# Attention, layer norms, top-8 expert routing and gated expert FFN

A Trainium2 kernel in raw Bass, and a series of changes to it. Each change is traced through the code, then its result is given.

The kernel handles 4096 tokens as 32 tiles of 128: a software-pipelined `frame` loop, with a front, a current and a rear tile, computes attention, the norms, the router logits and the top-8 choice, and the gpsimd engine scatters rows with their weights into an HBM `table`. After the counts per expert are known, a second loop of 144 steps gathers two 128-row tiles per step, runs the gated expert matmuls and adds the results into four HBM accumulators, which are summed at the end. Each engine runs its own instruction stream, and named semaphores order them: a producer raises one with `then_inc`, and a consumer waits for a count derived from the tile or step number. `run_frames` unrolls the first and last frames and puts the middle ones in a hardware loop. `settle` adds 1 to a semaphore of its engine's own at chosen points.

## The inputs

The reference program's inputs, by name, type and shape:

~~~text
x: float32 [64, 64, 256]
ctx_512: float32 [64, 64, 64]
L0_ffn_gate_w: float32 [256, 32]
L0_ffn_w_gate: float32 [32, 256, 96]
L0_ffn_w_up: float32 [32, 256, 96]
L0_ffn_w_down: float32 [32, 96, 256]
~~~

## The kernel

This version passes the check below. Parts that the changes do not touch are left out, as marked.

~~~python
from contextlib import ExitStack
import numpy as np
import concourse.bass as bass
from concourse import mybir
F32 = mybir.dt.float32
F32R = mybir.dt.float32r
BF16 = mybir.dt.bfloat16
I32 = mybir.dt.int32
U32 = mybir.dt.uint32
ALU = mybir.AluOpType
ACT = mybir.ActivationFunctionType
AX = mybir.AxisListType
P = 128
B, S, E = 64, 64, 256
KV, G, D = 8, 4, 8
T = B * S
NT = T // P
NX, K, I = 32, 8, 96
CAP = 2 * (T * K // NX)
REGION = T + P
NULL = NX * REGION
ROW = E + NX + 1
NB = -(-(T * K // P + NX) // 8) * 8
NS = NB // 2
KEY0 = 1 << 18
EPS = 1e-5
SCALE = float(D) ** -0.5
NACC = 4
VC = D + 1
WG = 4
CONST_COLS = {}
# ... lines 32 to 36 left out
NCONST = _at
NCH = NB // P + 1
def constants():
# ... lines 40 to 50 left out
    c[:, CONST_COLS["ones"]] = 1.0
    return c
class Step:
    def __init__(self, q, r, ring):
        self.q, self.r, self.ring = q, r, ring
    def at(self, d):
        return Step(self.q + (self.r + d) // self.ring, (self.r + d) % self.ring, self.ring)
    @property
    def n(self):
        return self.q * self.ring + self.r
    def within(self, count):
        return not isinstance(self.q, int) or 0 <= self.n < count
def run_frames(eng, frame, ring, first, loop_from, loop_to, last):
    for n in range(first, loop_from):
        frame(Step(n // ring, n % ring, ring))
    with eng.Fori(loop_from // ring, loop_to // ring) as i:
        for k in range(ring):
            frame(Step(i, k, ring))
    for n in range(loop_to, last + 1):
        frame(Step(n // ring, n % ring, ring))
def wait(eng, sem, value):
    if not isinstance(value, int) or value > 0:
        eng.wait_ge(sem, value)
def at_most(value, most):
    return min(value, most) if isinstance(value, int) else value
def settle(eng, turns):
    eng.sem_inc(turns, 1)
def build(nc, x, ctx_in, gate_w, w_gate, w_up, w_down, const, out):
    xf = x.rearrange("b s e -> (b s) e")
    cf = ctx_in.rearrange("b s e -> (b s) e")
    outf = out.rearrange("b s e -> (b s) e")
    table = nc.dram_tensor("table", (NULL + P, ROW), F32, kind="Internal").ap()
    acc = [nc.dram_tensor(f"acc{i}", (T + P, E), F32, kind="Internal").ap() for i in range(NACC)]
    with ExitStack() as stack:
        def sem(name):
            return stack.enter_context(nc.semaphore(name))
        def sems(name, n):
            return [sem(f"{name}{i}") for i in range(n)]
        def allocate(where):
            def sb(name, shape, dt=F32):
                return where.enter_context(nc.sbuf_tensor(name, shape, dt))
            return sb
        sb = allocate(stack)
        con = sb("con", [P, NCONST])
        tri_b = sb("tri_b", [P, P], BF16)
        ones_b = sb("ones_b", [P, P], BF16)
# ... lines 97 to 103 left out
        def cc(name):
            return con[:, CONST_COLS[name]]
        ident = cc("ident")
        phase_a = ExitStack()
# ... lines 108 to 131 left out
        x2_t = sb("x2_t", [P, 2, P])
        top = sb("top", [P, 8])
        neg_top = sb("neg_top", [P, 1])
        logits = sb("logits", [P, NX])
        ex = sb("ex", [P, NX])
        without = sb("without", [P, NX])
        mask = sb("mask", [P, NX], BF16)
        chosen = sb("chosen", [P, NX])
        w_sum = sb("w_sum", [P, 1])
# ... lines 141 to 173 left out
        CR = 4
        part = [[sb(f"part{i}_{a}", [P, CR * E]) for a in range(NACC)] for i in range(2)]
        phase_c.close()
        psum = stack.enter_context(nc.psum_tensor("psum", [P, 8, 512], F32))
        def bank(n, k=1):
            return psum[:, n:n + k, :].rearrange("p k c -> p (k c)")
        scores_p = [bank(0, 2), bank(2, 2)]
        sub_t_p = bank(4, 2)
        turn_p = bank(6)
        out_p = bank(7)[:, 0:KV * G * VC].rearrange("p (h c) -> p h c", c=VC)
        logits_p = turn_p[:, 0:NX]
        before_p = turn_p[:, 0:NX]
        tile_p = turn_p[:, NX:2 * NX]
        x_t_p = [bank(0), bank(1)]
        gu_p = [bank(2), bank(3)]
        h_t_p = bank(4)
        y_p = [bank(5), bank(6)]
        def key_view(jj, low):
            return k_parts[:, :, jj, low, :].rearrange("t jp (x d) -> t jp x d", d=D)
        def key_source(k, jj):
            return (ctx_t[k][:, 32 * jj:32 * jj + 32].rearrange("t (jp d) -> t jp d", d=D).unsqueeze(2)
                    .broadcast_to([P, 4, 4, D]))
        def query_source(jj):
            return (q_n[:, P * jj:P * jj + P].rearrange("t (n f) -> t n f", f=16).unsqueeze(2)
                    .broadcast_to([P, 8, 2, 16]))
        pool_turns = sem("pool_turns")
        dve_turns = sem("dve_turns")
        pe_turns = sem("pe_turns")
        consts_in = sem("consts_in")
        consts_made = sem("consts_made")
        ones_made = sem("ones_made")
        pool_ready = sem("pool_ready")
        stage_in = sems("stage_in", 2)
        stage_hi = sem("stage_hi")
        stage_lo = sem("stage_lo")
        x_q_in = sems("x_q_in", 2)
        x_r_in = sems("x_r_in", 2)
        ctx_in_s = sems("ctx_in_s", 2)
        ctx_v_in = sems("ctx_v_in", 2)
        x1_out = sems("x1_out", 2)
        zero_out = sem("zero_out")
        null_out = sem("null_out")
        k_hi = sem("k_hi")
        k_lo = sem("k_lo")
        k_turned = sem("k_turned")
        k_masked = sem("k_masked")
        v_copied = sem("v_copied")
# ... lines 221 to 235 left out
        x1_made = sem("x1_made")
        q_normed = sem("q_normed")
        q_hi = sem("q_hi")
        q_lo = sem("q_lo")
# ... lines 240 to 246 left out
        logits_made = sem("logits_made")
        logits_copied = sem("logits_copied")
        top_made = sem("top_made")
        neg_made = sem("neg_made")
        ex_made = sem("ex_made")
        without_made = sem("without_made")
        mask_made = sem("mask_made")
        chosen_made = sem("chosen_made")
        w_inv_made = sem("w_inv_made")
# ... lines 256 to 287 left out
        NGRP = NX // WG
        block = stack.enter_context(nc.Block())
        @block.sync
        def _(sp):
            sp.dma_start(con[:, :], const).then_inc(consts_in, 16)
            sp.dma_start(gw[:, :, :], gate_w.rearrange("(c p) e -> p c e", p=P)).then_inc(consts_in, 16)
            def load_gate_up(g):
                wait(sp, stage_lo, g - 1)
                for c in range(2):
                    for k, w in enumerate((w_gate, w_up)):
                        sp.dma_start(stage[g % 2][:, c, :, k * I:(k + 1) * I],
                                     w[WG * g:WG * g + WG, c * P:(c + 1) * P, :].rearrange("e p i -> p e i")
                                     ).then_inc(stage_in[g % 2], 16)
            def load_front(t):
                k = t.r
                wait(sp, q_normed, t.n - 1)
                sp.dma_start(x_q[k][:, :], xf[bass.ds(t.n * P, P), :]).then_inc(x_q_in[k], 16)
                wait(sp, k_lo, t.n - 1)
                sp.dma_start(ctx_t[k][:, :], cf[bass.ds(t.n * P, P), :]).then_inc(ctx_in_s[k], 16)
                wait(sp, v_copied, t.n - 1)
                for g in range(2):
                    sp.dma_start(ctx_v[k][S * g:S * g + S, :, :],
                                 cf[bass.ds(t.n * P, P), :].rearrange("(b t) f -> t b f", b=2)
                                 ).then_inc(ctx_v_in[k], 16)
            def frame(t):
                if t.at(2).within(NT):
                    load_front(t.at(2))
                if t.within(NT):
                    wait(sp, x1_made, t.n - 1)
                    sp.dma_start(x_r[t.r][:, :], xf[bass.ds(t.n * P, P), :]).then_inc(x_r_in[t.r], 16)
                if t.at(-1).within(NT):
                    u = t.at(-1)
                    wait(sp, x1_made, u.n + 1)
                    sp.dma_start(acc[0][bass.ds(u.n * P, P), :], x1[u.r][:, :]).then_inc(x1_out[u.r], 16)
# ... lines 322 to 334 left out
            def load_down(g):
                wait(sp, stage_lo, NGRP + g - 1)
                sp.dma_start(stage[g % 2][0:I, :, :, :].rearrange("i c e w -> i (c e w)")[:, 0:WG * E]
                             .rearrange("i (e h) -> i e h", h=E),
                             w_down[WG * g:WG * g + WG, :, :].rearrange("e i h -> i e h")
                             ).then_inc(stage_in[g % 2], 16)
# ... lines 341 to 353 left out
            def load_rows(s):
                wait(sp, x_turned, s.n - 1)
                wait(sp, tokens_made, s.n - 1)
                for i in range(2):
                    at = sp.value_load(tile_rows[0:1, bass.ds(s.n * 2 + i, 1)], min_val=0, max_val=NULL)
                    sp.dma_start(rows[s.r % 2][:, i, :], table[bass.ds(at, P), :]).then_inc(rows_in[s.r % 2], 16)
            run_frames(sp, load_rows, 4, 0, 4, NS, NS - 1)
            for a in range(NACC):
                wait(sp, added[a], 16 * NB // NACC)
            wait(sp, zero_out, 16 * (3 * (NACC - 1) + 1))
            chunks = [[a_[0:T, :].rearrange("(p r) e -> p (r e)", p=P)[:, n * CR * E:(n + 1) * CR * E] for a_ in acc]
                      for n in range(T // P // CR)]
            final = [outf.rearrange("(p r) e -> p (r e)", p=P)[:, n * CR * E:(n + 1) * CR * E]
                     for n in range(T // P // CR)]
            for n in range(len(chunks) + 1):
                if n < len(chunks):
                    wait(sp, out_done[n % 2], 16 * (n // 2))
                    for a in range(NACC):
                        sp.dma_start(part[n % 2][a][:, :], chunks[n][a]).then_inc(part_in[n % 2], 16)
                if n >= 1:
                    wait(sp, summed, n)
                    sp.dma_start(final[n - 1], part[(n - 1) % 2][0][:, :]).then_inc(out_done[(n - 1) % 2], 16)
            for k in range(2):
                wait(sp, out_done[k], 16 * len(chunks) // 2)
        @block.gpsimd
        def _(pool):
            turns = pool_turns
            pool.memset(zeros[:, :], 0.0).then_inc(pool_ready, 1)
            pool.memset(half[:, :], -0.5).then_inc(pool_ready, 1)
            wait(pool, consts_made, 7)
            pool.memset(pad_row[:, 0:ROW - 1], 0.0).then_inc(pool_ready, 1)
            wait(pool, pool_ready, 3)
            def frame(t):
                if t.within(NT + 1) or t.at(1).within(NT):
                    lo = 0 if t.at(-1).within(NT) else 1
                    hi = 2 if t.at(1).within(NT) else 1
                    if lo < hi:
                        wait(pool, var_made, t.n + 2)
                        wait(pool, shift_made, t.n + 1)
                        wait(pool, row_normed, t.n - 1)
                        wait(pool, q_normed, at_most(t.n + 1, NT))
                        pool.tensor_tensor(rstd[:, lo:hi], var_eps[:, lo:hi], half[:, lo:hi],
                                           ALU.pow).then_inc(rstd_made, 1)
                if t.at(-2).within(NT):
                    u = t.at(-2)
                    wait(pool, slots_made, u.n + 1)
                    wait(pool, row_weighted, u.n + 1)
                    wait(pool, row_named, u.n + 1)
                    wait(pool, row_normed, u.n + 1)
                    settle(pool, turns)
                    for k in range(K):
                        pool.indirect_dma_start(out=table[:, :],
                                                out_offset=bass.IndirectOffsetOnAxis(ap=slot[u.r][:, k:k + 1], axis=0),
                                                in_=row[u.r][:, :], in_offset=None).then_inc(sent[u.r], 16)
            run_frames(pool, frame, 2, -1, 2, 30, NT + 1)
            wait(pool, zero_out, 16 * (3 * (NACC - 1) + 1))
            for k in range(2):
                wait(pool, x1_out[k], 16 * (NT // 2))
            def add(s):
                for i in range(2):
                    a = (2 * s.r + i) % NACC
                    wait(pool, added[a], 16 * (s.q * 2 + s.r // 2))
                    wait(pool, y_copied, s.n + 1)
                    settle(pool, turns)
                    pool.indirect_dma_start(out=acc[a][:, :],
                                            out_offset=bass.IndirectOffsetOnAxis(ap=tokens[s.r][:, i:i + 1], axis=0),
                                            in_=y[s.r][:, i, :], in_offset=None,
                                            compute_op=ALU.add).then_inc(added[a], 16)
            run_frames(pool, add, 4, 0, 4, NS, NS - 1)
        @block.scalar
        def _(act):
            for g in range(NGRP):
                wait(act, stage_in[g % 2], 64 * (g // 2 + 1))
                wide = slice(WG * 2 * I * g, WG * 2 * I * (g + 1))
                act.copy(w_gu[0][:, :, wide],
                         stage[g % 2][:, :, :, :].rearrange("p c e w -> p c (e w)")).then_inc(stage_hi, 1)
            wait(act, consts_in, 32)
            wait(act, ones_made, 6)
            def frame(t):
                front, rear = t.at(1), t.at(-1)
                if front.within(NT):
                    k = front.r
                    wait(act, ctx_in_s[k], 16 * (front.q + 1))
# ... lines 437 to 455 left out
                def probabilities(u):
                    wait(act, sub_turned[u], t.n + 1)
                    wait(act, attended[u], t.n)
                    act.activation(probs[u][:, :, :].rearrange("p x s -> p (x s)"), sub_t_p,
                                   ACT.Exp, scale=SCALE).then_inc(probs_made[u], 1)
# ... lines 461 to 468 left out
                if front.within(NT):
# ... lines 470 to 472 left out
                    act.activation(q_n[:, :], x_q[k][:, :], ACT.Identity, bias=shift[:, 1:2],
                                   scale=rstd[:, 1:2]).then_inc(q_normed, 1)
                    wait(act, q_normed, front.n + 1)
                    for u in range(2):
                        wait(act, q_turned[u], front.n)
# ... lines 478 to 480 left out
                if rear.within(NT):
# ... lines 482 to 485 left out
                    wait(act, chosen_made, rear.n)
                    act.activation(ex[:, :], logits[:, :], ACT.Exp, bias=neg_top[:, 0:1]).then_inc(ex_made, 1)
                if t.within(NT):
                    probabilities(1)
# ... lines 490 to 514 left out
                if s.within(NS):
                    wait(act, gu_made, s.n + 1)
                    wait(act, inner_made, s.n - 1)
                    act.activation(gated[s.r % 2][:, :, :],
                                   gu_p[s.r % 2][:, 0:4 * I].rearrange("p (i w) -> p i w", i=2)[:, :, 0:I],
                                   ACT.Silu).then_inc(gated_made, 1)
                if h.within(NS):
                    wait(act, h_turned, h.n + 1)
                    wait(act, y_made, h.n - 1)
                    act.copy(h_t[0][h.r % 2][:, :, :].rearrange("i k t -> i (k t)"),
                             h_t_p[0:I, 0:2 * P]).then_inc(h_hi, 1)
                if b.within(NS):
                    wait(act, y_made, b.n + 1)
                    for i in range(2):
                        wait(act, added[(2 * b.r + i) % NACC], 16 * (b.q * 2 + b.r // 2 - 1))
                    act.copy(y[b.r][:, :, :].rearrange("p i e -> p (i e)"), y_p[b.r % 2]).then_inc(y_copied, 1)
            run_frames(act, frame_b, 4, -1, 4, NS - 4, NS + 1)
        @block.vector
        def _(dve):
            turns = dve_turns
            wait(dve, consts_in, 32)
            dve.tensor_copy(tri_b[:, :], cc("tri")).then_inc(consts_made, 1)
            dve.tensor_copy(ones_b[:, :], cc("ones")).then_inc(consts_made, 1)
            dve.tensor_copy(key_base[:, :], cc("key0")).then_inc(consts_made, 1)
            dve.tensor_copy(pad_row[:, ROW - 1:ROW].bitcast(U32), cc("pad")).then_inc(consts_made, 1)
            for k in range(2):
                dve.tensor_copy(row[k][:, ROW - 1:ROW].bitcast(I32), cc("tok")[:, k:k + 1]).then_inc(consts_made, 1)
            dve.memset(stats[:, :, :], 0.0).then_inc(consts_made, 1)
            for k in range(2):
                dve.memset(q_t[k][:, :, S:2 * S].bitcast(F32), 0.0).then_inc(ones_made, 1)
                dve.memset(v_t[k][:, :, :, :], 0.0).then_inc(ones_made, 1)
            wait(dve, ones_made, 4)
            for k in range(2):
                for g in range(2):
                    last = dve.memset(v_t[k][S * g:S * g + S, :, :, VC * g + D:VC * g + VC], 1.0)
                last.then_inc(ones_made, 1)
            for g in range(NGRP):
                wait(dve, stage_hi, g + 1)
                wide = slice(WG * 2 * I * g, WG * 2 * I * (g + 1))
                dve.tensor_tensor(w_gu[1][:, :, wide], stage[g % 2][:, :, :, :].rearrange("p c e w -> p c (e w)"),
                                  w_gu[0][:, :, wide].bitcast(F32), ALU.subtract).then_inc(stage_lo, 1)
            def frame(t):
                front, rear = t.at(1), t.at(-1)
                def unit_max(u):
                    wait(dve, scored[u], t.n + 1)
                    wait(dve, sub_made[u], t.n)
                    dve.tensor_reduce(s_max[u][:, :], scores_p[u].rearrange("p (x t) -> p x t", t=S),
                                      AX.X, ALU.max).then_inc(max_made[u], 1)
                def unit_sub(u):
                    wait(dve, max_made[u], t.n + 1)
                    wait(dve, sub_turned[u], t.n)
                    dve.tensor_tensor(s_sub[u][:, :, :], scores_p[u].rearrange("p (x t) -> p x t", t=S),
                                      s_max[u][:, :].unsqueeze(2).broadcast_to([P, 16, S]),
                                      ALU.subtract).then_inc(sub_made[u], 1)
                if t.within(NT):
                    unit_max(0)
                    unit_sub(0)
                lo = 0 if rear.within(NT) else 1
                hi = 2 if front.within(NT) else 1
                if front.within(NT):
                    k = front.r
                    wait(dve, x_q_in[k], 16 * (front.q + 1))
                    wait(dve, aggr1, front.n)
                    dve.bn_stats(stats[:, 1, :], x_q[k][:, :]).then_inc(stats1, 1)
                if rear.within(NT):
                    k = rear.r
                    for u in range(2):
                        wait(dve, attended[u], rear.n + 1)
                    wait(dve, att_made, rear.n)
                    dve.reciprocal(inv[:, :], out_p[:, :, D]).then_inc(inv_made, 1)
                    wait(dve, inv_made, rear.n + 1)
                    wait(dve, x1_made, rear.n)
                    dve.tensor_tensor(att[:, :].rearrange("p (h d) -> p h d", d=D), out_p[:, :, 0:D],
                                      inv[:, :].unsqueeze(2).broadcast_to([P, KV * G, D]),
                                      ALU.mult).then_inc(att_made, 1)
                    wait(dve, att_made, rear.n + 1)
                    wait(dve, x_r_in[k], 16 * (rear.q + 1))
                    wait(dve, x1_out[k], 16 * rear.q)
                    wait(dve, row_normed, rear.n - 1)
                    dve.tensor_tensor(x1[k][:, :], att[:, :], x_r[k][:, :], ALU.add).then_inc(x1_made, 1)
                if front.within(NT):
                    wait(dve, stats1, front.n + 1)
                    wait(dve, shift_made, front.n)
                    settle(dve, turns)
                    dve.bn_aggr(mean_var[:, 1, :], stats[:, 1, :]).then_inc(aggr1, 1)
                if rear.within(NT):
                    wait(dve, x1_made, rear.n + 1)
                    wait(dve, aggr2, rear.n)
                    dve.bn_stats(stats[:, 0, :], x1[rear.r][:, :]).then_inc(stats2, 1)
                    wait(dve, stats2, rear.n + 1)
                    wait(dve, shift_made, t.n + 1)
                    settle(dve, turns)
                    dve.bn_aggr(mean_var[:, 0, :], stats[:, 0, :]).then_inc(aggr2, 1)
                    wait(dve, aggr2, rear.n + 1)
                if lo < hi:
                    if front.within(NT):
                        wait(dve, aggr1, front.n + 1)
                    wait(dve, rstd_made, t.n + 1)
                    dve.tensor_scalar(var_eps[:, lo:hi], mean_var[:, lo:hi, 1], EPS, None,
                                      ALU.add).then_inc(var_made, 1)
                if t.within(NT):
                    unit_max(1)
                if front.within(NT):
                    wait(dve, k_hi, front.n + 1)
                    for jj in range(2):
                        last = dve.tensor_tensor(key_view(jj, 1).bitcast(F32R), key_source(front.r, jj),
                                                 key_view(jj, 0), ALU.subtract)
                    last.then_inc(k_lo, 1)
                if lo < hi:
                    wait(dve, rstd_made, t.n + 2)
                    wait(dve, row_normed, rear.n)
                    wait(dve, q_normed, at_most(t.n + 1, NT))
                    dve.scalar_tensor_tensor(out=shift[:, lo:hi], in0=mean_var[:, lo:hi, 0], scalar=-1.0,
                                             in1=rstd[:, lo:hi], op0=ALU.mult, op1=ALU.mult).then_inc(shift_made, 1)
                if t.within(NT):
                    unit_sub(1)
                if front.within(NT):
                    wait(dve, q_hi, front.n + 1)
                    for jj in range(2):
                        last = dve.tensor_tensor(q_parts[:, :, jj, 1:4:2, :].bitcast(F32R), query_source(jj),
                                                 q_parts[:, :, jj, 0:4:2, :], ALU.subtract)
                    last.then_inc(q_lo, 1)
                if rear.within(NT):
                    k = rear.r
                    wait(dve, logits_made, rear.n + 1)
                    wait(dve, ex_made, rear.n)
                    dve.tensor_copy(logits[:, :], logits_p).then_inc(logits_copied, 1)
                    wait(dve, logits_copied, rear.n + 1)
                    settle(dve, turns)
                    dve.max(top[:, :], logits[:, :]).then_inc(top_made, 1)
                    wait(dve, top_made, rear.n + 1)
                    dve.tensor_scalar(neg_top[:, :], top[:, 0:1], -1.0, None, ALU.mult).then_inc(neg_made, 1)
                    wait(dve, mask_made, rear.n)
                    settle(dve, turns)
                    dve.match_replace(without[:, :], top[:, :], logits[:, :], -3.0e38).then_inc(without_made, 1)
                    wait(dve, without_made, rear.n + 1)
                    wait(dve, counted, rear.n)
                    dve.tensor_tensor(mask[:, :], without[:, :], logits[:, :], ALU.not_equal).then_inc(mask_made, 1)
                    wait(dve, sent[k], 16 * K * rear.q)
                    dve.tensor_scalar(row[k][:, ROW - 1:ROW].bitcast(I32), row[k][:, ROW - 1:ROW].bitcast(I32),
                                      float(2 * P), None, ALU.add).then_inc(row_named, 1)
                    wait(dve, mask_made, rear.n + 1)
                    wait(dve, ex_made, rear.n + 1)
                    wait(dve, row_weighted, rear.n)
                    dve.tensor_tensor_reduce(chosen[:, :], ex[:, :], mask[:, :], 1.0, 0.0, ALU.mult, ALU.add,
                                             w_sum[:, :]).then_inc(chosen_made, 1)
                    wait(dve, chosen_made, rear.n + 1)
                    dve.reciprocal(w_inv[:, :], w_sum[:, :]).then_inc(w_inv_made, 1)
                    wait(dve, w_inv_made, rear.n + 1)
                    dve.tensor_scalar(row[k][:, E:E + NX], chosen[:, :], w_inv[:, 0:1], None,
                                      ALU.mult).then_inc(row_weighted, 1)
                    wait(dve, counted, rear.n + 1)
                    wait(dve, key_made, rear.n)
                    wait(dve, base_moved, rear.n)
                    dve.tensor_tensor(key_free[:, :], key_base[:, :], before_p, ALU.subtract).then_inc(free_made, 1)
                    wait(dve, free_made, rear.n + 1)
                    dve.tensor_tensor(key_base[:, :], key_base[:, :], tile_p, ALU.subtract).then_inc(base_moved, 1)
                    wait(dve, key8_made, rear.n)
                    dve.tensor_tensor(key[:, :], key_free[:, :], mask[:, :], ALU.mult).then_inc(key_made, 1)
                    wait(dve, key_made, rear.n + 1)
                    wait(dve, slots_made, rear.n)
                    settle(dve, turns)
                    dve.max(key8[:, :], key[:, :]).then_inc(key8_made, 1)
                    wait(dve, key8_made, rear.n + 1)
                    dve.tensor_scalar(slot[k][:, :], key8[:, :], -1.0, float(KEY0), ALU.mult,
                                      ALU.add).then_inc(slots_made, 1)
            run_frames(dve, frame, 2, -1, 2, 30, NT)
            steps = [0]
            def then(ins):
                steps[0] += 1
                ins.then_inc(table_step, 1)
                dve.wait_ge(table_step, steps[0])
            wait(dve, base_moved, NT)
            then(dve.tensor_tensor(count[:, :], cc("key0"), key_base[:, :], ALU.subtract))
            then(dve.tensor_scalar(count[:, :], count[:, :], float(CAP), None, ALU.min))
            wide = [P, NX, CAP // P]
            then(dve.tensor_tensor(count_le[:, :, :], count[:, :].unsqueeze(2).broadcast_to(wide),
                                   cc("steps").unsqueeze(1).broadcast_to(wide), ALU.is_gt))
            then(dve.tensor_reduce(tiles[:, :], count_le[:, :, :], AX.X, ALU.add))
            then(dve.tensor_tensor_scan(tiles_end[:, :], cc("ones")[:, 0:NX], tiles[:, :], 0.0, ALU.mult, ALU.add))
            wide = [P, NCH, NX]
# ... lines 696 to 704 left out
            then(dve.scalar_tensor_tensor(out=values[:, 0, :], in0=expert[:, :], scalar=float(REGION),
                                          in1=inside[:, :], op0=ALU.mult, op1=ALU.add))
            then(dve.tensor_scalar(values[:, 1, :], expert[:, :], float(NX - 1), None, ALU.min))
            dve.tensor_tensor(pad_f[:, :], count[:, :], cc("ebase"), ALU.add).then_inc(values_made, 1)
            wait(dve, values_made, 1)
# ... lines 710 to 747 left out
                            scalar=weight[s.r % 2][:, i:i + 1],
                            in1=gu_p[s.r % 2][:, 2 * I * i + I:2 * I * (i + 1)], op0=ALU.mult, op1=ALU.mult)
                    last.then_inc(inner_made, 1)
                if h.within(NS):
                    wait(dve, h_hi, h.n + 1)
                    dve.tensor_tensor(h_t[1][h.r % 2][:, :, :].rearrange("i k t -> i (k t)"), h_t_p[0:I, 0:2 * P],
                                      h_t[0][h.r % 2][:, :, :].rearrange("i k t -> i (k t)").bitcast(F32),
                                      ALU.subtract).then_inc(h_lo, 1)
            run_frames(dve, frame_b, 4, -1, 4, NS - 4, NS)
            for n in range(T // P // CR):
                a = part[n % 2]
                wait(dve, part_in[n % 2], 16 * NACC * (n // 2 + 1))
                dve.tensor_tensor(a[0][:, :], a[0][:, :], a[1][:, :], ALU.add).then_inc(half_sum[0], 1)
                dve.tensor_tensor(a[2][:, :], a[2][:, :], a[3][:, :], ALU.add).then_inc(half_sum[1], 1)
                wait(dve, half_sum[0], n + 1)
                wait(dve, half_sum[1], n + 1)
                dve.tensor_tensor(a[0][:, :], a[0][:, :], a[2][:, :], ALU.add).then_inc(summed, 1)
        @block.tensor
        def _(pe):
            turns = pe_turns
            wait(pe, consts_in, 32)
            wait(pe, consts_made, 7)
            def frame(t):
                front, rear = t.at(1), t.at(-1)
                k = t.r
                def scores(u):
                    wait(pe, k_masked, t.n + 1)
                    wait(pe, q_copied[u], t.n + 1)
                    wait(pe, sub_made[u], t.n)
                    for jp in (2 * u, 2 * u + 1):
                        for gp in range(2):
                            for jj in range(2):
                                for b in range(2):
                                    col = (((jp % 2) * 2 + gp) * P) + 512 * jj
                                    r = slice(64 * jj, 64 * jj + 64)
                                    last = pe.matmul(scores_p[u][:, col:col + P],
                                                     q_t[k][r, 2 * jp + gp, S * b:S * b + P],
                                                     k_t[k][r, 2 * jp + b, :, :].rearrange("r g t -> r (g t)"),
                                                     start=(b == 0), stop=(b == 1))
                    last.then_inc(scored[u], 1)
                def turn_sub(u):
                    wait(pe, sub_made[u], t.n + 1)
                    wait(pe, probs_made[1 - u], t.n + u)
                    flat = s_sub[u][:, :, :].rearrange("p x t -> p (x t)")
                    for n in range(8):
                        last = pe.transpose(sub_t_p[:, n * P:(n + 1) * P], flat[:, n * P:(n + 1) * P], ident)
                    last.then_inc(sub_turned[u], 1)
# ... lines 795 to 808 left out
                def turn_q(u):
                    if u == 0:
                        wait(pe, q_lo, front.n + 1)
                        wait(pe, logits_copied, rear.n + 1)
                    else:
                        wait(pe, q_copied[0], front.n + 1)
                    for n in range(4):
                        last = pe.transpose(turn_p[:, n * P:(n + 1) * P],
                                            q_parts[:, 4 * u + n, :, :, :].rearrange("t jj p f -> t (jj p f)"), ident)
                    last.then_inc(q_turned[u], 1)
# ... lines 819 to 831 left out
                if rear.within(NT):
                    wait(pe, row_normed, rear.n + 1)
                    if front.within(NT):
                        wait(pe, k_masked, front.n + 1)
                    else:
                        wait(pe, base_moved, rear.n)
                    for c in range(2):
# ... lines 839 to 842 left out
                if rear.within(NT):
                    wait(pe, x2_copied, rear.n + 1)
                    for c in range(2):
                        last = pe.matmul(logits_p, x2_t[:, c, :], gw[:, c, :], start=(c == 0), stop=(c == 1))
                    last.then_inc(logits_made, 1)
                if t.within(NT):
# ... lines 849 to 857 left out
                if rear.within(NT):
                    wait(pe, mask_made, rear.n + 1)
                    if front.within(NT):
                        wait(pe, q_copied[1], front.n + 1)
                    else:
                        wait(pe, logits_copied, rear.n + 1)
                    pe.matmul(before_p, tri_b[:, :], mask[:, :], start=True, stop=True)
                    pe.matmul(tile_p, ones_b[:, :], mask[:, :], start=True, stop=True).then_inc(counted, 1)
            run_frames(pe, frame, 2, -1, 2, 30, NT)
            wait(pe, values_made, 1)
            for v in range(2):
                for c in range(NCH):
                    col = (v * NCH + c) * P
                    last = pe.matmul(bank(0, 2)[0:1, col:col + P], values[:, v, c:c + 1], ident, start=True,
                                     stop=True)
            last.then_inc(values_turned, 1)
            wait(pe, values_turned, 1)
            pe.matmul(bank(2)[0:1, 0:1], values[:, 0, 0:1], ident[:, 0:1], start=True, stop=True).then_inc(routed, 1)
            wait(pe, tiles_known, 2)
            def frame_b(s):
                f, h, b = s.at(1), s.at(-1), s.at(-2)
                if f.within(NS):
                    wait(pe, rows_in[f.r % 2], 32 * (2 * f.q + f.r // 2 + 1))
                    wait(pe, x_lo, f.n - 1)
                    for i in range(2):
                        for c in range(2):
                            last = pe.transpose(x_t_p[f.r % 2][:, (2 * i + c) * P:(2 * i + c + 1) * P],
                                                rows[f.r % 2][:, i, c * P:(c + 1) * P], ident)
                    last.then_inc(x_turned, 1)
                if s.within(NS):
                    wait(pe, x_lo, s.n + 1)
                    wait(pe, inner_made, s.n - 1)
                    settle(pe, turns)
                    for i in range(2):
                        at = pe.value_load(tile_rows[0:1, bass.ds(s.n * 2 + (NCH * P + i), 1)], min_val=0,
                                           max_val=NX - 1)
                        todo = [(c, xp, wp) for c in range(2) for xp, wp in ((0, 0), (0, 1), (1, 0))]
                        for n, (c, xp, wp) in enumerate(todo):
                            last = pe.matmul(gu_p[s.r % 2][:, 2 * I * i:2 * I * (i + 1)],
                                             x_t[xp][s.r % 2][:, i, c, :],
                                             w_gu[wp][:, c, bass.ds(at * (2 * I), 2 * I)],
                                             start=(n == 0), stop=(n == len(todo) - 1))
                    last.then_inc(gu_made, 1)
                if h.within(NS):
                    wait(pe, inner_made, h.n + 1)
                    wait(pe, h_lo, h.n)
                    for i in range(2):
                        last = pe.transpose(h_t_p[0:I, i * P:(i + 1) * P], inner[h.r % 2][:, i, :], ident)
                    last.then_inc(h_turned, 1)
                if b.within(NS):
                    wait(pe, h_lo, b.n + 1)
                    wait(pe, y_copied, b.n - 1)
                    wait(pe, stage_lo, 2 * NGRP)
                    settle(pe, turns)
                    for i in range(2):
                        at = pe.value_load(tile_rows[0:1, bass.ds(b.n * 2 + (NCH * P + i), 1)], min_val=0,
                                           max_val=NX - 1)
                        todo = ((0, 0), (0, 1), (1, 0))
                        for n, (hp, wp) in enumerate(todo):
                            last = pe.matmul(y_p[b.r % 2][:, i * E:(i + 1) * E], h_t[hp][b.r % 2][:, i, :],
                                             w_dn[wp][:, bass.ds(at * E, E)], start=(n == 0), stop=(n == 2))
                    last.then_inc(y_made, 1)
            run_frames(pe, frame_b, 4, -1, 4, NS - 4, NS + 1)
def kernel(x, ctx_512, L0_ffn_gate_w, L0_ffn_w_gate, L0_ffn_w_up, L0_ffn_w_down):
    import concourse.bacc as bacc
    from concourse.bass_utils import run_bass_kernel_spmd
    arrays = {"x": x, "ctx_in": ctx_512, "gate_w": L0_ffn_gate_w, "w_gate": L0_ffn_w_gate,
              "w_up": L0_ffn_w_up, "w_down": L0_ffn_w_down, "const": constants()}
    arrays = {name: np.ascontiguousarray(a) for name, a in arrays.items()}
    nc = bacc.Bacc("TRN2", target_bir_lowering=False, num_devices=1)
    ins = [nc.dram_tensor(name, a.shape, mybir.dt.from_np(a.dtype), kind="ExternalInput").ap()
           for name, a in arrays.items()]
    out = nc.dram_tensor("out", (B, S, E), F32, kind="ExternalOutput").ap()
    build(nc, *ins, out)
    r = run_bass_kernel_spmd(nc, [arrays], core_ids=[0])
    return r.results[0]["out"]
~~~

## The check

Each version is built for the chip and then run in the instruction-level simulator with its race detector on. The run must end, and the outputs must be finite and agree with the reference within bounds. A version can fail by a data race (a PSUM bank conflict among them), a semaphore race, a deadlock, NaN or inf, wrong values, a read of memory that it has not written, or a refusal by the build. The simulator fills memory that was never written with NaN and refuses most reads of bytes that still belong to an earlier tile.

## Change 1, to the kernel above

~~~diff
--- before.py
+++ after.py
@@ -196,9 +196,6 @@
         def query_source(jj):
             return (q_n[:, P * jj:P * jj + P].rearrange("t (n f) -> t n f", f=16).unsqueeze(2)
                     .broadcast_to([P, 8, 2, 16]))
-        pool_turns = sem("pool_turns")
-        dve_turns = sem("dve_turns")
-        pe_turns = sem("pe_turns")
         consts_in = sem("consts_in")
         consts_made = sem("consts_made")
         ones_made = sem("ones_made")
@@ -377,7 +374,6 @@
                 wait(sp, out_done[k], 16 * len(chunks) // 2)
         @block.gpsimd
         def _(pool):
-            turns = pool_turns
             pool.memset(zeros[:, :], 0.0).then_inc(pool_ready, 1)
             pool.memset(half[:, :], -0.5).then_inc(pool_ready, 1)
             wait(pool, consts_made, 7)
@@ -396,11 +392,11 @@
                                            ALU.pow).then_inc(rstd_made, 1)
                 if t.at(-2).within(NT):
                     u = t.at(-2)
+                    settle(pool, consts_in)
                     wait(pool, slots_made, u.n + 1)
                     wait(pool, row_weighted, u.n + 1)
                     wait(pool, row_named, u.n + 1)
                     wait(pool, row_normed, u.n + 1)
-                    settle(pool, turns)
                     for k in range(K):
                         pool.indirect_dma_start(out=table[:, :],
                                                 out_offset=bass.IndirectOffsetOnAxis(ap=slot[u.r][:, k:k + 1], axis=0),
@@ -412,9 +408,9 @@
             def add(s):
                 for i in range(2):
                     a = (2 * s.r + i) % NACC
+                    settle(pool, consts_in)
                     wait(pool, added[a], 16 * (s.q * 2 + s.r // 2))
                     wait(pool, y_copied, s.n + 1)
-                    settle(pool, turns)
                     pool.indirect_dma_start(out=acc[a][:, :],
                                             out_offset=bass.IndirectOffsetOnAxis(ap=tokens[s.r][:, i:i + 1], axis=0),
                                             in_=y[s.r][:, i, :], in_offset=None,
@@ -531,7 +527,6 @@
             run_frames(act, frame_b, 4, -1, 4, NS - 4, NS + 1)
         @block.vector
         def _(dve):
-            turns = dve_turns
             wait(dve, consts_in, 32)
             dve.tensor_copy(tri_b[:, :], cc("tri")).then_inc(consts_made, 1)
             dve.tensor_copy(ones_b[:, :], cc("ones")).then_inc(consts_made, 1)
@@ -593,17 +588,17 @@
                     wait(dve, row_normed, rear.n - 1)
                     dve.tensor_tensor(x1[k][:, :], att[:, :], x_r[k][:, :], ALU.add).then_inc(x1_made, 1)
                 if front.within(NT):
+                    settle(dve, consts_in)
                     wait(dve, stats1, front.n + 1)
                     wait(dve, shift_made, front.n)
-                    settle(dve, turns)
                     dve.bn_aggr(mean_var[:, 1, :], stats[:, 1, :]).then_inc(aggr1, 1)
                 if rear.within(NT):
                     wait(dve, x1_made, rear.n + 1)
                     wait(dve, aggr2, rear.n)
                     dve.bn_stats(stats[:, 0, :], x1[rear.r][:, :]).then_inc(stats2, 1)
+                    settle(dve, consts_in)
                     wait(dve, stats2, rear.n + 1)
                     wait(dve, shift_made, t.n + 1)
-                    settle(dve, turns)
                     dve.bn_aggr(mean_var[:, 0, :], stats[:, 0, :]).then_inc(aggr2, 1)
                     wait(dve, aggr2, rear.n + 1)
                 if lo < hi:
@@ -639,13 +634,13 @@
                     wait(dve, logits_made, rear.n + 1)
                     wait(dve, ex_made, rear.n)
                     dve.tensor_copy(logits[:, :], logits_p).then_inc(logits_copied, 1)
+                    settle(dve, consts_in)
                     wait(dve, logits_copied, rear.n + 1)
-                    settle(dve, turns)
                     dve.max(top[:, :], logits[:, :]).then_inc(top_made, 1)
                     wait(dve, top_made, rear.n + 1)
                     dve.tensor_scalar(neg_top[:, :], top[:, 0:1], -1.0, None, ALU.mult).then_inc(neg_made, 1)
+                    settle(dve, consts_in)
                     wait(dve, mask_made, rear.n)
-                    settle(dve, turns)
                     dve.match_replace(without[:, :], top[:, :], logits[:, :], -3.0e38).then_inc(without_made, 1)
                     wait(dve, without_made, rear.n + 1)
                     wait(dve, counted, rear.n)
@@ -671,9 +666,9 @@
                     dve.tensor_tensor(key_base[:, :], key_base[:, :], tile_p, ALU.subtract).then_inc(base_moved, 1)
                     wait(dve, key8_made, rear.n)
                     dve.tensor_tensor(key[:, :], key_free[:, :], mask[:, :], ALU.mult).then_inc(key_made, 1)
+                    settle(dve, consts_in)
                     wait(dve, key_made, rear.n + 1)
                     wait(dve, slots_made, rear.n)
-                    settle(dve, turns)
                     dve.max(key8[:, :], key[:, :]).then_inc(key8_made, 1)
                     wait(dve, key8_made, rear.n + 1)
                     dve.tensor_scalar(slot[k][:, :], key8[:, :], -1.0, float(KEY0), ALU.mult,
@@ -764,7 +759,6 @@
                 dve.tensor_tensor(a[0][:, :], a[0][:, :], a[2][:, :], ALU.add).then_inc(summed, 1)
         @block.tensor
         def _(pe):
-            turns = pe_turns
             wait(pe, consts_in, 32)
             wait(pe, consts_made, 7)
             def frame(t):
@@ -885,9 +879,9 @@
                                                 rows[f.r % 2][:, i, c * P:(c + 1) * P], ident)
                     last.then_inc(x_turned, 1)
                 if s.within(NS):
+                    settle(pe, consts_in)
                     wait(pe, x_lo, s.n + 1)
                     wait(pe, inner_made, s.n - 1)
-                    settle(pe, turns)
                     for i in range(2):
                         at = pe.value_load(tile_rows[0:1, bass.ds(s.n * 2 + (NCH * P + i), 1)], min_val=0,
                                            max_val=NX - 1)
@@ -905,10 +899,10 @@
                         last = pe.transpose(h_t_p[0:I, i * P:(i + 1) * P], inner[h.r % 2][:, i, :], ident)
                     last.then_inc(h_turned, 1)
                 if b.within(NS):
+                    settle(pe, consts_in)
                     wait(pe, h_lo, b.n + 1)
                     wait(pe, y_copied, b.n - 1)
                     wait(pe, stage_lo, 2 * NGRP)
-                    settle(pe, turns)
                     for i in range(2):
                         at = pe.value_load(tile_rows[0:1, bass.ds(b.n * 2 + (NCH * P + i), 1)], min_val=0,
                                            max_val=NX - 1)
~~~

The change drops `pool_turns`, `dve_turns` and `pe_turns`, makes `settle` add 1 to `consts_in` instead, and moves each `settle` call ahead of waits it used to follow. Two things are to be checked: whether `bn_aggr`, `max`, `match_replace`, the indirect DMAs and the `value_load` reads stay ordered after their inputs, and whether `consts_in` at 32 always means that both loads have landed.

The moved calls still run `eng.sem_inc(turns, 1)`, which waits for nothing and touches no tile, and every old `wait` line is kept. `bn_aggr` on `stats[:, 1, :]` has `wait(dve, stats1, front.n + 1)` in front of it, `max` into `key8` has `key_made` at `rear.n + 1`, and `match_replace` has `logits_copied` and `top_made` at `rear.n + 1` further up its stream. Each scatter follows its four waits at `u.n + 1`, each accumulate follows `added[a]` and `y_copied`, and the `value_load` reads follow `wait(pe, tiles_known, 2)`. The orders are unchanged.

`consts_in` gets 16 from each of two loads, 32 together. The vector engine adds to it only behind its own `wait(dve, consts_in, 32)`, and the tensor engine, in `frame_b`, behind `wait(pe, consts_in, 32)`. The gpsimd engine adds behind `wait(pool, consts_made, 7)`, whose seven increments the vector engine gives after that same 32. No extra count exists before both loads have landed, so `wait(act, consts_in, 32)` cannot pass early.

Verdict: it passes the check.

Result: the version passed the check.

## Change 2, on top of change 1

~~~diff
--- before.py
+++ after.py
@@ -71,10 +71,8 @@
 def wait(eng, sem, value):
     if not isinstance(value, int) or value > 0:
         eng.wait_ge(sem, value)
-def at_most(value, most):
-    return min(value, most) if isinstance(value, int) else value
-def settle(eng, turns):
-    eng.sem_inc(turns, 1)
+def settle(eng, sem):
+    eng.wait_ge(sem, 32)
 def build(nc, x, ctx_in, gate_w, w_gate, w_up, w_down, const, out):
     xf = x.rearrange("b s e -> (b s) e")
     cf = ctx_in.rearrange("b s e -> (b s) e")
@@ -387,7 +385,7 @@
                         wait(pool, var_made, t.n + 2)
                         wait(pool, shift_made, t.n + 1)
                         wait(pool, row_normed, t.n - 1)
-                        wait(pool, q_normed, at_most(t.n + 1, NT))
+                        wait(pool, q_normed, t.n + 1)
                         pool.tensor_tensor(rstd[:, lo:hi], var_eps[:, lo:hi], half[:, lo:hi],
                                            ALU.pow).then_inc(rstd_made, 1)
                 if t.at(-2).within(NT):
@@ -618,7 +616,7 @@
                 if lo < hi:
                     wait(dve, rstd_made, t.n + 2)
                     wait(dve, row_normed, rear.n)
-                    wait(dve, q_normed, at_most(t.n + 1, NT))
+                    wait(dve, q_normed, t.n + 1)
                     dve.scalar_tensor_tensor(out=shift[:, lo:hi], in0=mean_var[:, lo:hi, 0], scalar=-1.0,
                                              in1=rstd[:, lo:hi], op0=ALU.mult, op1=ALU.mult).then_inc(shift_made, 1)
                 if t.within(NT):
~~~

The change makes `settle` wait for `consts_in` to reach 32 instead of incrementing it, and replaces `at_most(t.n + 1, NT)` with `t.n + 1` in the `q_normed` waits of the gpsimd and vector engines. Two things are to be checked: whether `consts_in` reaches 32 from its two loads alone, and whether `q_normed` reaches `t.n + 1` in every frame that waits on it.

The loads of `con` and `gw` on the sync engine each carry `.then_inc(consts_in, 16)`, and no wait precedes them. 16 + 16 = 32, and a wait does not lower a semaphore, so every `settle` passes once both loads have landed.

`q_normed` is raised by the activation into `q_n`, under `if front.within(NT):`, once per tile: 32 in all. The gpsimd frames run from -1 to `NT + 1`. At `t.n` = 32 `t.within(NT + 1)` holds, `lo` is 0 and `hi` is 1, so the `rstd` block is entered and `wait(pool, q_normed, t.n + 1)` asks for 33. That count never comes, and `rstd_made` stays at 33, one for each frame from -1 to 31.

In its frame 32 the vector engine stops at `wait(dve, rstd_made, t.n + 2)`, which needs 34. Its own uncapped `q_normed` wait, two lines below, is the same fault but is not reached. `shift_made` stays at 33, and the 32nd `base_moved` and `slots_made` never come.

Verdict: it deadlocks.

Result: the version deadlocked.

~~~text
DeadlockException: Deadlock detected!
simulate(): machine quiescent with 6 timeline(s) still parked — deadlock:
  The program has branches, so an instruction said to be still to come may never run.
  Core 0: PL is stuck at I-843 (TensorTensor, kernel.py:389): q_normed (Sem147) is 32 and must be >= 33. Everything found on this core that adds to it has run; ACT I-1279 (Activation, kernel.py:467) is the last in program order.
  Core 0: PE is stuck at I-3653 (EventSemaphore, just before kernel.py:831): row_normed (Sem154) is 31 and must be >= 32. ACT I-1317 (Activation, kernel.py:461) would add 1, but comes 1 instruction after I-1316, where ACT is stuck.
[cut]
~~~

## Change 3, to the kernel above

~~~diff
--- before.py
+++ after.py
@@ -623,7 +623,7 @@
                 if lo < hi:
                     wait(dve, rstd_made, t.n + 2)
                     wait(dve, row_normed, rear.n)
-                    wait(dve, q_normed, at_most(t.n + 1, NT))
+                    wait(dve, q_normed, t.n + 1)
                     dve.scalar_tensor_tensor(out=shift[:, lo:hi], in0=mean_var[:, lo:hi, 0], scalar=-1.0,
                                              in1=rstd[:, lo:hi], op0=ALU.mult, op1=ALU.mult).then_inc(shift_made, 1)
                 if t.within(NT):
@@ -639,8 +639,8 @@
                     wait(dve, logits_made, rear.n + 1)
                     wait(dve, ex_made, rear.n)
                     dve.tensor_copy(logits[:, :], logits_p).then_inc(logits_copied, 1)
+                    settle(dve, consts_in)
                     wait(dve, logits_copied, rear.n + 1)
-                    settle(dve, turns)
                     dve.max(top[:, :], logits[:, :]).then_inc(top_made, 1)
                     wait(dve, top_made, rear.n + 1)
                     dve.tensor_scalar(neg_top[:, :], top[:, 0:1], -1.0, None, ALU.mult).then_inc(neg_made, 1)
~~~

The change waits for `q_normed` at `t.n + 1` without the cap before `shift` is written, and replaces the `settle` before the first `dve.max` with one on `consts_in`, placed ahead of the `logits_copied` wait. Two things are to be checked: whether `q_normed` reaches `t.n + 1` in every frame where `lo < hi`, and whether `dve.max` into `top` stays ordered after the copy into `logits`.

`q_normed` is raised by the activation into `q_n`, which stands under `if front.within(NT):`, so tiles 0 to 31 give 32 increments. The vector frames run from -1 to `NT` = 32. At `t.n` = 32 `rear.n` is 31, so `lo` is 0; `front.n` is 33, so `hi` is 1, and the `shift` block is entered. The gpsimd engine keeps its cap, waits for 32 and gives the 34th `rstd_made`, so the vector engine passes that wait. It then stops at `wait(dve, q_normed, t.n + 1)`, which asks for 33 of a semaphore that ends at 32.

`wait(dve, logits_copied, rear.n + 1)` now stands directly before `dve.max`, so the copy into `logits` is complete when `max` starts. The added counts on `consts_in` come after this engine's own wait for 32. This place holds.

The stop leaves `shift_made` at 33 and, further down the same frame, `base_moved` and `slots_made` at 31. In frame 33 the gpsimd engine needs `slots_made` at 32, so it halts too.

Verdict: it deadlocks.

Result: the version deadlocked.

~~~text
DeadlockException: Deadlock detected!
simulate(): machine quiescent with 6 timeline(s) still parked — deadlock:
  The program has branches, so an instruction said to be still to come may never run.
  Core 0: DVE is stuck at I-2107 (TensorScalarPtr, kernel.py:627): q_normed (Sem150) is 32 and must be >= 33. Everything found on this core that adds to it has run; ACT I-1279 (Activation, kernel.py:473) is the last in program order.
  Core 0: PE is stuck at I-3653 (EventSemaphore, just before kernel.py:839): row_normed (Sem157) is 31 and must be >= 32. ACT I-1317 (Activation, kernel.py:467) would add 1, but comes 1 instruction after I-1316, where ACT is stuck.
[cut]
~~~

## Change 4, on top of change 1

~~~diff
--- before.py
+++ after.py
@@ -73,8 +73,8 @@
         eng.wait_ge(sem, value)
 def at_most(value, most):
     return min(value, most) if isinstance(value, int) else value
-def settle(eng, turns):
-    eng.sem_inc(turns, 1)
+def settle(eng, sem):
+    eng.wait_ge(sem, 32)
 def build(nc, x, ctx_in, gate_w, w_gate, w_up, w_down, const, out):
     xf = x.rearrange("b s e -> (b s) e")
     cf = ctx_in.rearrange("b s e -> (b s) e")
~~~

The change makes `settle` wait for `consts_in` to reach 32 instead of adding 1 to it. Two things are to be checked: whether the two loads on the sync engine alone bring `consts_in` to 32 for every engine that calls `settle`, and whether the instructions that follow each `settle` are ordered by their own semaphore waits without the increment.

The sync engine starts the loads of `con` and `gw` first, each with `.then_inc(consts_in, 16)`, so `consts_in` reaches 32 without any help from `settle`. The Trainium skill, page "DMA: Bandwidth & Descriptors", says that only the full count shows that a transfer has landed; 32 is the full count of both. The vector and tensor engines have already waited for 32 at their start. The gpsimd engine reaches its first `settle` behind `wait(pool, consts_made, 7)`, which the vector engine satisfies after its own 32. A wait does not lower the count, so every `settle`, inside the loops too, passes.

The increment was no one's ordering: the printed waits on `consts_in` all ask for 32, which the loads supply. `bn_aggr` has `stats1` or `stats2`, the two `max` calls have `logits_copied` and `key_made`, the scatters have `slots_made`, `row_weighted`, `row_named` and `row_normed`, and the expert matmuls have `x_lo` or `h_lo`. Each stands between `settle` and its instruction.

Verdict: it passes the check.

Result: the version passed the check.
